# A change to a kernel

A Trainium2 kernel in raw Bass. Each change is traced through the code before it is run; then its result is given, and at the end why.

## The inputs

From the reference program:

~~~python
kernel_name = 'mk_lm_tower_d1_tok_ids256_r4_4b3253'
~~~

The reference program's inputs, by name, type and shape:

~~~text
x: int32 [64, 256]
L0_tok_emb: float32 [50257, 64]
L0_tok_W: float32 [64, 64, 9]
L0_tok_b: float32 [64]
L0_attn_kw1: float32 [64, 64]
L0_attn_kb1: float32 [64]
L0_attn_kw2: float32 [32, 64]
L0_attn_kb2: float32 [32]
L0_attn_qw1: float32 [64, 64]
L0_attn_qb1: float32 [64]
L0_attn_qw2: float32 [32, 64]
L0_attn_qb2: float32 [32]
L0_attn_vw: float32 [64, 64]
L0_attn_vb: float32 [64]
L0_ffn_W1: float32 [64, 256]
L0_ffn_b1: float32 [256]
L0_ffn_Wg: float32 [256, 8]
L0_ffn_bg: float32 [8]
L0_ffn_Wd: float32 [8, 256, 64]
L0_ffn_bd: float32 [8, 64]
~~~

## The kernel

This version passes the check below.

~~~python
import numpy as np
import concourse.bass as bass
from concourse import mybir
from contextlib import ExitStack
fp32 = mybir.dt.float32
fp32r = mybir.dt.float32r
int32 = mybir.dt.int32
ALU = mybir.AluOpType
ACT = mybir.ActivationFunctionType
AX = mybir.AxisListType.X
P = 128
BATCH, SEQ = 64, 256
D = 64
VOCAB, KSIZE = 50257, 9
REACH = KSIZE // 2
PHASES = 32
HIDDEN, EXPERTS = 256, 8
EPS = 1e-5
TOKENS = BATCH * SEQ
TILES = TOKENS // P
GT = 8
GROUPS = TILES // GT
HALF = GT // 2 * P
WINDOW = KSIZE * D
BLOCKS = (WINDOW + P - 1) // P
EDGE = 2 * REACH
LAST_START = VOCAB - KSIZE
WIN_COLS = WINDOW + 2 * EDGE + 1
TAIL = WIN_COLS - (BLOCKS - 1) * P
PI_BELOW = float(np.nextafter(np.float32(np.pi), np.float32(0)))
LAG_CONV, LAG_FEATURES, LAG_ATTEND, LAG_FFN = 0, 1, 2, 3
ITERATIONS = GROUPS + LAG_FFN
BANK_JOBS = {
    0: [("window0", 0), ("window2", 0), ("window4", 0), ("window6", 0), ("window8", 0)],
    1: [("window1", 0), ("window3", 0), ("window5", 0), ("window7", 0), ("window9", 0)],
    2: [("retrieved", 2), ("down_bias", 3), ("conv", 0)],
    3: [("retrieved_tok", 2), ("weights_ch", 3), ("conv_tok", 0)],
    4: [("ffn_in0", 3), ("up0", 3), ("up2", 3), ("attn_in0", 1), ("hidden0", 1), ("gate", 3), ("value0", 1),
        ("phase_k", 1)],
    5: [("ffn_in1", 3), ("up1", 3), ("up3", 3), ("attn_in1", 1), ("hidden1", 1), ("gate_tok", 3), ("value1", 1),
        ("phase_q", 1)],
    6: [("scores0_early", 2), ("scores1_early", 2), ("expert0", 3), ("expert2", 3), ("expert4", 3), ("expert6", 3)],
    7: [("scores0_late", 2), ("scores1_late", 2), ("expert1", 3), ("expert3", 3), ("expert5", 3), ("expert7", 3)],
}
BANK_OF = {job: bank for bank, jobs in BANK_JOBS.items() for job, _ in jobs}
def jobs_before(job, i, groups):
    jobs = BANK_JOBS[BANK_OF[job]]
    count, reached = 0, False
    for name, lag in jobs:
        reached = reached or name == job
        if isinstance(i, int):
            count += min(max(i - lag, 0), groups)
            if not reached and 0 <= i - lag < groups:
                count += 1
        else:
            count += -lag + (0 if reached else 1)
    return count if isinstance(i, int) else i * len(jobs) + count
class Chain:
    def __init__(self, engine, sem, group, steps, done=0):
        self.engine, self.sem, self.base, self.steps, self.n = engine, sem, group * steps, steps, done
    def __call__(self, instruction):
        self.n += 1
        instruction.then_inc(self.sem, 1)
        self.engine.wait_ge(self.sem, self.base + self.n)
    def end(self):
        assert self.n == self.steps
def over_last(ap, n):
    return ap.unsqueeze(2).broadcast_to([ap.shape[0], ap.shape[1], n])
def build(nc, x, emb, conv_w, conv_b, kw1, kb1, kw2, kb2, qw1, qb1, qw2, qb2, vw, vb,
          w1, b1, wg, bg, wd, bd, out, groups=GROUPS):
    iterations = groups + LAG_FFN
    tiles = groups * GT
    with ExitStack() as ctx:
        def sb(name, shape, dt=fp32):
            return ctx.enter_context(nc.sbuf_tensor(name, shape, dt))
        def sem(name):
            return ctx.enter_context(nc.semaphore(name))
        ident = sb("ident", [P, P])
        mask = sb("mask", [P, 3 * P])
        norm = sb("norm", [P, 3 * P])
        priority = sb("priority", [P, EXPERTS])
        edge_ids = sb("edge_ids", [P, 2 * EDGE])
        conv_wt = sb("conv_wt", [P, BLOCKS, D])
        conv_rows = sb("conv_rows", [D, KSIZE, D])
        edge_rows = sb("edge_rows", [2 * (EDGE + KSIZE), D])
        edge_cols = sb("edge_cols", [D, 2 * (EDGE + KSIZE)])
        edge_diff = sb("edge_diff", [D, KSIZE, 2 * EDGE])
        kq_raw = sb("kq_raw", [P, P])
        kq_hi = sb("kq_hi", [P, P], fp32r)
        kq_lo = sb("kq_lo", [P, P], fp32r)
        v_raw = sb("v_raw", [P, 3 * D])
        v_parts = sb("v_parts", [P, 4 * D], fp32r)
        up_raw = sb("up_raw", [P, HIDDEN])
        up_hi = sb("up_hi", [P, HIDDEN], fp32r)
        up_lo = sb("up_lo", [P, HIDDEN], fp32r)
        down_hi = sb("down_hi", [P, 2, EXPERTS * D], fp32r)
        down_lo = sb("down_lo", [P, 2, EXPERTS * D], fp32r)
        phase_k_w = sb("phase_k_w", [P, D])
        phase_q_w = sb("phase_q_w", [P, D])
        gate_w = sb("gate_w", [P, 2, D])
        down_b = sb("down_b", [GT * EXPERTS, GT * D])
        hidden_b = sb("hidden_b", [P, 1])
        phase_k_b = sb("phase_k_b", [P, 1])
        phase_q_b = sb("phase_q_b", [P, 1])
        v_b = sb("v_b", [P, D])
        up_b = sb("up_b", [P, 2])
        gate_b = sb("gate_b", [P, 1])
        fold = sb("fold", [P, 1])
        sin_scale = sb("sin_scale", [P, 1])
        sin_shift = sb("sin_shift", [P, 1])
        minus_half = sb("minus_half", [P, GT])
        x_rows = sb("x_rows", [P, P], int32)
        x_float = sb("x_float", [P, P])
        x_edge = sb("x_edge", [P, TILES])
        x_start_f = sb("x_start_f", [P, TILES])
        x_start = sb("x_start", [P, TILES], int32)
        start8 = sb("start8", [P, GT], int32)
        h_all = sb("h_all", [P, TILES, D])
        window = sb("window", [P, GT, WIN_COLS])
        window_t = sb("window_t", [P, BLOCKS, GT * P])
        conv_ch = sb("conv_ch", [P, HALF])
        sums = {s: sb(f"sums{s}", [P, GT]) for s in (1, 2)}
        neg_mean = {s: sb(f"neg_mean{s}", [P, GT]) for s in (1, 2)}
        variance = {s: sb(f"variance{s}", [P, GT]) for s in (1, 2)}
        rstd = {s: sb(f"rstd{s}", [P, GT]) for s in (1, 2)}
        centred = {s: sb(f"centred{s}", [P, GT, D]) for s in (1, 2)}
        squares = sb("squares", [P, GT, D])
        normed = {s: sb(f"normed{s}", [P, GT, 2, D]) for s in (1, 2)}
        normed_t = {s: sb(f"normed_t{s}", [P, GT * P], fp32r) for s in (1, 2)}
        hidden = sb("hidden", [P, GT * P])
        turn = {s: sb(f"turn_{s}", [P, HALF]) for s in "kq"}
        folded = {s: sb(f"folded_{s}", [P, HALF]) for s in "kq"}
        feature_k = sb("feature_k", [P, HALF])
        feature_q = sb("feature_q", [P, 2, HALF])
        value_hi = sb("value_hi", [P, GT, D])
        value = sb("value", [P, GT, D])
        attn = sb("attn", [P, 2, 2, 3 * P])
        retrieved = sb("retrieved", [P, HALF])
        act = sb("act", [P, 2, GT * P])
        act_hi = sb("act_hi", [P, 2, GT * P], fp32r)
        act_lo = sb("act_lo", [P, 2, GT * P], fp32r)
        logits_ch = sb("logits_ch", [P, HALF])
        top = sb("top", [P, GT])
        below = sb("below", [P, GT, EXPERTS])
        ranked = sb("ranked", [P, GT, EXPERTS])
        first = sb("first", [P, GT])
        chosen = sb("chosen", [P, GT, EXPERTS])
        exps = sb("exps", [P, GT, EXPERTS])
        total = sb("total", [P, GT])
        top_prob = sb("top_prob", [P, GT])
        weight = sb("weight", [P, 2 * GT, EXPERTS])
        weight_ch = sb("weight_ch", [GT * EXPERTS, P])
        picked = sb("picked", [P, GT, EXPERTS * D])
        down_raw = picked[:, 0:2, :]
        add4 = sb("add4", [P, 2, 4 * D])
        add2 = sb("add2", [P, 2, 2 * D])
        expert_out = sb("expert_out", [P, GT, D])
        base = sb("base", [P, GT, D])
        result = sb("result", [P, GT, D])
        carrier = sb("carrier", [P, 1])
        warm = sb("warm", [P, 1])
        bank = [ctx.enter_context(nc.psum_tensor(f"bank{b}", [P, 512], fp32)) for b in range(8)]
        full = [sem(f"bank{b}_full") for b in range(8)]
        free = [sem(f"bank{b}_free") for b in range(8)]
        s_x = sem("s_x")
        s_conv_w = sem("s_conv_w")
        s_edge_rows = sem("s_edge_rows")
        s_loads = sem("s_loads")
        s_const = sem("s_const")
        s_row_const = sem("s_row_const")
        s_ident = sem("s_ident")
        s_zero = sem("s_zero")
        s_norm = sem("s_norm")
        s_sqrt = sem("s_sqrt")
        s_setup_pe = sem("s_setup_pe")
        s_x_float = sem("s_x_float")
        s_edge_cols = sem("s_edge_cols")
        s_edge_diff = sem("s_edge_diff")
        s_conv_ready = sem("s_conv_ready")
        s_weights_ready = sem("s_weights_ready")
        gathered = [sem(f"gathered{h}") for h in range(2)]
        gather_ready = sem("gather_ready")
        window_cols = sem("window_cols")
        rstd_ready = {s: sem(f"rstd_ready{s}") for s in (1, 2)}
        normed_ready = {s: sem(f"normed_ready{s}") for s in (1, 2)}
        folded_ready = sem("folded_ready")
        feature_ready = sem("feature_ready")
        split_hi = sem("split_hi")
        value_part = sem("value_part")
        wait_carried = sem("wait_carried")
        split_ready = sem("split_ready")
        expert_sum = sem("expert_sum")
        exps_ready = sem("exps_ready")
        weight_ready = sem("weight_ready")
        result_ready = sem("result_ready")
        stored = sem("stored")
        chain_ln = {s: sem(f"chain_ln{s}") for s in (1, 2)}
        chain_soft = sem("chain_soft")
        chain_adds = sem("chain_adds")
        chain_setup = sem("chain_setup")
        LN_STEPS, SOFT_STEPS, ADD_STEPS, SETUP_STEPS = 8, 6, 8, 10
        ZEROED, CONSTS_EARLY, CONSTS, LOADS = 6, 7, 9, 38
        block = ctx.enter_context(nc.Block())
        def emit(body):
            def program(eng):
                lead = LAG_FFN + 1
                for i in range(lead):
                    body(eng, i)
                if groups - 1 > lead:
                    with eng.Fori(lead, groups - 1) as i:
                        body(eng, i)
                for i in range(max(groups - 1, lead), iterations):
                    body(eng, i)
            return program
        def runs(i, lag):
            return not isinstance(i, int) or 0 <= i - lag < groups
        def windows_first(i):
            return isinstance(i, int) and i < LAG_FFN
        def wait_full(eng, job, i):
            eng.wait_ge(full[BANK_OF[job]], jobs_before(job, i, groups) + 1)
        def wait_free(eng, job, i):
            n = jobs_before(job, i, groups)
            if not isinstance(n, int) or n > 0:
                eng.wait_ge(free[BANK_OF[job]], n)
        def wait_taken(eng, job, i):
            eng.wait_ge(free[BANK_OF[job]], jobs_before(job, i, groups) + 1)
        def tiles_of(ap, g):
            return ap[:, bass.ds(g * GT, GT), :]
        def by_half(b):
            return bank[b][:, :].rearrange("p (s h d) -> p h s d", h=2, d=D)
        @block.sync
        def _(sp):
            n_rows = tiles
            sp.dma_start(x_rows[0:n_rows, :], x.rearrange("(t p) -> t p", p=P)[0:n_rows, :]).then_inc(s_x, 16)
            k = EDGE + KSIZE
            sp.dma_start(edge_rows[0:EDGE, :], emb[0:1, :].broadcast_to([EDGE, D])).then_inc(s_edge_rows, 16)
            sp.dma_start(edge_rows[EDGE:k, :], emb[0:KSIZE, :]).then_inc(s_edge_rows, 16)
            sp.dma_start(edge_rows[k:k + KSIZE, :], emb[LAST_START:VOCAB, :]).then_inc(s_edge_rows, 16)
            sp.dma_start(edge_rows[k + KSIZE:2 * k, :],
                         emb[VOCAB - 1:VOCAB, :].broadcast_to([EDGE, D])).then_inc(s_edge_rows, 16)
            whole = (BLOCKS - 1) * P
            sp.dma_start(conv_wt[:, 0:BLOCKS - 1, :],
                         conv_w[0:whole, :].rearrange("(k p) o -> p k o", p=P)).then_inc(s_conv_w, 16)
            sp.dma_start(conv_wt[0:D, BLOCKS - 1, :], conv_w[whole:WINDOW, :]).then_inc(s_conv_w, 16)
            sp.dma_start(conv_wt[TAIL - 1:TAIL, BLOCKS - 1, :],
                         conv_b.rearrange("(a o) -> a o", a=1)).then_inc(s_conv_w, 16)
            sp.dma_start(conv_rows[:, :, :], conv_w.rearrange("(k p) o -> p k o", p=D)).then_inc(s_conv_w, 16)
            sp.wait_ge(s_zero, ZEROED)
            loads = []
            for r in (0, D):
                loads += [(kq_raw[r:r + D, 0:D], kw1), (kq_raw[r:r + D, D:P], qw1), (v_raw[r:r + D, 0:D], vw), (up_raw[r:r + D, :], w1)]
            for c in (0, PHASES):
                loads += [(phase_k_w[0:D, c:c + PHASES], kw2), (phase_q_w[D:P, c:c + PHASES], qw2)]
            loads += [(gate_w[:, :, 0:EXPERTS], wg.rearrange("(k p) e -> p k e", p=P))]
            wd_v = wd.rearrange("e (k p) d -> k p e d", p=P)
            for c in range(2):
                loads += [(down_raw[:, c, :].rearrange("p (e d) -> p e d", e=EXPERTS), wd_v[c])]
            for t in range(GT):
                loads += [(down_b[t * EXPERTS:(t + 1) * EXPERTS, t * D:(t + 1) * D], bd)]
            def column(v):
                return v.rearrange("(p a) -> p a", a=1)
            loads += [(hidden_b[0:D, :], column(kb1)), (hidden_b[D:P, :], column(qb1)),
                      (v_b[:, :], vb.rearrange("(a d) -> a d", a=1).broadcast_to([P, D])),
                      (gate_b[0:EXPERTS, :], column(bg)), (gate_b[D:D + EXPERTS, :], column(bg)),
                      (up_b[:, 0:1], column(b1[0:P])), (up_b[:, 1:2], column(b1[P:HIDDEN]))]
            for r in range(0, P, PHASES):
                loads += [(phase_k_b[r:r + PHASES, :], column(kb2)), (phase_q_b[r:r + PHASES, :], column(qb2))]
            assert len(loads) == LOADS
            for dst, src in loads:
                sp.dma_start(dst, src).then_inc(s_loads, 16)
            def store(eng, i):
                if runs(i, LAG_FFN):
                    g = i - LAG_FFN
                    eng.wait_ge(result_ready, g + 1)
                    dst = out.rearrange("(t p) d -> p t d", p=P)[:, bass.ds(g * GT, GT), :]
                    eng.dma_start(dst, result[:, :, :]).then_inc(stored, 16)
            emit(store)(sp)
            sp.wait_ge(stored, 16 * groups)
        @block.gpsimd
        def _(pool):
            G = nc.gpsimd
            G.memset(ident[:, :], 0.0).then_inc(s_ident, 1)
            pool.wait_ge(s_ident, 1)
            G.affine_select(out=ident[:, :], in_=ident[:, :], compare_op=ALU.not_equal, fill=1.0, base=0,
                            pattern=[[-1, P]], channel_multiplier=1).then_inc(s_ident, 1)
            for tile in (v_raw, phase_k_w, phase_q_w, gate_w, gate_b, down_b):
                ap = tile[:, :, :] if len(tile.shape) == 3 else tile[:, :]
                G.memset(ap, 0.0).then_inc(s_zero, 1)
            G.iota(edge_ids[:, 0:EDGE], pattern=[[1, EDGE]], base=-REACH, channel_multiplier=0,
                   allow_small_or_imprecise_dtypes=True).then_inc(s_const, 1)
            G.iota(edge_ids[:, EDGE:2 * EDGE], pattern=[[1, EDGE]], base=VOCAB - REACH, channel_multiplier=0,
                   allow_small_or_imprecise_dtypes=True).then_inc(s_const, 1)
            G.iota(priority[:, :], pattern=[[-1, EXPERTS]], base=EXPERTS, channel_multiplier=0,
                   allow_small_or_imprecise_dtypes=True).then_inc(s_const, 1)
            G.memset(window[:, :, WIN_COLS - 1:WIN_COLS], 1.0).then_inc(s_const, 1)
            G.memset(minus_half[:, :], -0.5).then_inc(s_const, 1)
            G.memset(weight[:, :, :], 0.0).then_inc(s_const, 1)
            G.memset(feature_q[:, :, :], 0.0).then_inc(s_const, 1)
            G.iota(norm[:, :], pattern=[[PHASES, 3 * P]], base=PHASES, channel_multiplier=0,
                   allow_small_or_imprecise_dtypes=True).then_inc(s_norm, 1)
            pool.wait_ge(s_norm, 1)
            G.iota(norm[:, 2 * P:3 * P], pattern=[[PHASES, P]], base=PHASES * (P + 1), channel_multiplier=0,
                   allow_small_or_imprecise_dtypes=True).then_inc(s_norm, 1)
            def gather(eng, g, half, i=None):
                if i is not None:
                    wait_full(eng, f"window{BLOCKS * half + BLOCKS - 1}", i)
                    eng.wait_ge(gather_ready, g + 1)
                    if not isinstance(g, int) or g > 1 or half > 0:
                        eng.wait_ge(wait_carried, 2 * (g - 1) + half)
                    G.tensor_tensor(carrier[:, :], minus_half[:, 0:1], minus_half[:, 0:1], ALU.add)\
                        .then_inc(wait_carried, 1)
                for t in range(4 * half, 4 * half + 4):
                    eng.indirect_dma_start(
                        out=window[:, t, 0:WINDOW], out_offset=None, in_=emb,
                        in_offset=bass.IndirectOffsetOnAxis(ap=start8[:, t:t + 1], axis=0),
                    ).then_inc(gathered[half], 16)
            pool.wait_ge(gather_ready, 1)
            gather(pool, 0, 0)
            gather(pool, 0, 1)
            pool.wait_ge(s_norm, 3)
            G.affine_select(out=mask[:, 0:2 * P], in_=mask[:, 0:2 * P], compare_op=ALU.is_ge, fill=0.0, base=0,
                            pattern=[[1, 2 * P]], channel_multiplier=-1).then_inc(s_const, 1)
            G.affine_select(out=mask[:, 2 * P:3 * P], in_=mask[:, 2 * P:3 * P], compare_op=ALU.is_ge, fill=0.0,
                            base=0, pattern=[[1, P]], channel_multiplier=-1).then_inc(s_const, 1)
            def inverse_root(eng, s, g):
                eng.wait_ge(chain_ln[s], g * LN_STEPS + 6)
                G.tensor_tensor(rstd[s][:, :], variance[s][:, :], minus_half[:, :], ALU.pow)\
                    .then_inc(rstd_ready[s], 1)
            def body(eng, i):
                attend, ffn, more = runs(i, LAG_ATTEND), runs(i, LAG_FFN), runs(i + 1, LAG_CONV)
                g = i - LAG_FFN
                chain = Chain(eng, chain_adds, g, ADD_STEPS)
                def add_pair(pair, before_last=None):
                    two = slice(2 * pair, 2 * pair + 2)
                    wait_taken(eng, f"expert{2 * pair + 1}", i)
                    chain(G.tensor_tensor(add4[:, :, :], picked[:, two, 0:4 * D], picked[:, two, 4 * D:8 * D],
                                          ALU.add))
                    chain(G.tensor_tensor(add2[:, :, :], add4[:, :, 0:2 * D], add4[:, :, 2 * D:4 * D], ALU.add))
                    last = G.tensor_tensor(expert_out[:, two, :], add2[:, :, 0:D], add2[:, :, D:2 * D], ALU.add)
                    if pair == GT // 2 - 1:
                        last.then_inc(expert_sum, 1)
                if more:
                    gather(eng, i + 1, 0, i)
                if attend:
                    inverse_root(eng, 2, i - LAG_ATTEND)
                if more:
                    gather(eng, i + 1, 1, i)
                if ffn:
                    add_pair(0)
                    add_pair(1)
                if runs(i, LAG_CONV):
                    inverse_root(eng, 1, i)
                if ffn:
                    add_pair(2)
                    add_pair(3)
                    chain.end()
                    eng.wait_ge(expert_sum, g + 1)
                    wait_taken(eng, "down_bias", i)
                    if not isinstance(g, int) or g > 0:
                        eng.wait_ge(stored, 16 * g)
                    G.tensor_tensor(result[:, :, :], expert_out[:, :, :], base[:, :, :], ALU.add)\
                        .then_inc(result_ready, 1)
            emit(body)(pool)
        @block.scalar
        def _(sc):
            S = nc.scalar
            sc.wait_ge(s_norm, 2)
            S.activation(norm[:, :], norm[:, :], ACT.Sqrt).then_inc(s_sqrt, 1)
            sc.wait_ge(s_edge_cols, 1)
            S.activation(edge_cols[:, :], bank[7][0:D, 0:2 * (EDGE + KSIZE)], ACT.Copy).then_inc(s_edge_cols, 1)
            sc.wait_ge(s_row_const, 12)
            def copy_out(eng, dst, job, i):
                wait_full(eng, job, i)
                S.activation(dst, bank[BANK_OF[job]][:, :], ACT.Copy).then_inc(free[BANK_OF[job]], 1)
            def copy_window(eng, n, i):
                half, k = divmod(n, BLOCKS)
                rows = P if k < BLOCKS - 1 else TAIL
                job = f"window{n}"
                wait_full(eng, job, i)
                S.activation(window_t[0:rows, k, half * HALF:(half + 1) * HALF], bank[BANK_OF[job]][0:rows, :],
                             ACT.Copy).then_inc(free[BANK_OF[job]], 1)
            def body(eng, i):
                conv, features, attend, ffn = (runs(i, lag) for lag in
                                               (LAG_CONV, LAG_FEATURES, LAG_ATTEND, LAG_FFN))
                def halves(ap, half):
                    return ap[:, half * HALF:(half + 1) * HALF]
                def windows(*which):
                    for n in which:
                        if conv:
                            copy_window(eng, n, i)
                def later_windows(*which):
                    if not windows_first(i):
                        windows(*which)
                if isinstance(i, int) and i == LAG_FEATURES:
                    eng.wait_ge(s_loads, 16 * LOADS)
                if windows_first(i):
                    windows(*range(2 * BLOCKS))
                if ffn:
                    g = i - LAG_FFN
                    for half in range(2):
                        copy_out(eng, halves(normed_t[2], half), f"ffn_in{half}", i)
                if ffn:
                    for n in range(4):
                        half, part = divmod(n, 2)
                        job = f"up{n}"
                        if n == 2:
                            later_windows(0, 1)
                        wait_full(eng, job, i)
                        S.activation(act[:, part, half * HALF:(half + 1) * HALF], bank[BANK_OF[job]][:, :],
                                     ACT.Gelu, bias=up_b[:, part:part + 1]).then_inc(free[BANK_OF[job]], 1)
                else:
                    later_windows(0, 1)
                later_windows(2)
                if features:
                    for half in range(2):
                        copy_out(eng, halves(normed_t[1], half), f"attn_in{half}", i)
                if attend:
                    copy_out(eng, retrieved[:, :], "retrieved", i)
                if features:
                    for half in range(2):
                        job = f"hidden{half}"
                        wait_full(eng, job, i)
                        S.activation(halves(hidden, half), bank[BANK_OF[job]][:, :],
                                     ACT.Tanh, bias=hidden_b[:, 0:1]).then_inc(free[BANK_OF[job]], 1)
                later_windows(3)
                if ffn:
                    S.activation(warm[:, :], sin_shift[:, :], ACT.Exp)
                    wait_full(eng, "gate", i)
                    S.activation(logits_ch[:, :], bank[4][:, :], ACT.Identity, bias=gate_b[:, 0:1])\
                        .then_inc(free[4], 1)
                later_windows(4, 5)
                if ffn:
                    eng.wait_ge(chain_soft, g * SOFT_STEPS + 2)
                    S.activation(exps[:, :, :], below[:, :, :], ACT.Exp).then_inc(exps_ready, 1)
                later_windows(6, 7, 8, 9)
                if ffn:
                    wait_full(eng, "weights_ch", i)
                    S.activation(weight_ch[:, :], bank[3][0:GT * EXPERTS, 0:P], ACT.Copy).then_inc(free[3], 1)
                if features:
                    for s, bias in (("k", phase_k_b), ("q", phase_q_b)):
                        job = f"phase_{s}"
                        wait_full(eng, job, i)
                        S.activation(turn[s][:, :], bank[BANK_OF[job]][:, :], ACT.Tanh, bias=bias[:, 0:1])\
                            .then_inc(free[BANK_OF[job]], 1)
                    def sine(dst, s, rows):
                        S.activation(dst, folded[s][rows, :], ACT.Sin, scale=sin_scale[rows, 0:1],
                                     bias=sin_shift[rows, 0:1]).then_inc(feature_ready, 1)
                    g = i - LAG_FEATURES
                    eng.wait_ge(folded_ready, 2 * g + 1)
                    sine(feature_k[:, :], "k", slice(0, P))
                    eng.wait_ge(folded_ready, 2 * g + 2)
                    for half in range(2):
                        rows = slice(half * D, (half + 1) * D)
                        sine(feature_q[rows, half, :], "q", rows)
                S.activation(warm[:, :], sin_shift[:, :], ACT.Gelu)
                if conv:
                    copy_out(eng, conv_ch[:, :], "conv", i)
                    wait_full(eng, "conv_tok", i)
                    S.activation(tiles_of(h_all, i).rearrange("p (h s) d -> p h s d", h=2), by_half(3),
                                 ACT.Copy).then_inc(free[3], 1)
            emit(body)(sc)
        @block.vector
        def _(dve):
            V = nc.vector
            link = Chain(dve, chain_setup, 0, SETUP_STEPS)
            for q in range(4):
                rows = slice(32 * q, 32 * q + 32)
                cosine = q % 2 == 0
                V.memset(fold[rows, :], -1.0 if cosine else 1.0).then_inc(s_row_const, 1)
                V.memset(sin_scale[rows, :], -PI_BELOW if cosine else PI_BELOW).then_inc(s_row_const, 1)
                V.memset(sin_shift[rows, :], float(np.pi / 2) if cosine else 0.0).then_inc(s_row_const, 1)
            dve.wait_ge(s_x, 16)
            V.tensor_copy(x_float[0:tiles, :], x_rows[0:tiles, :]).then_inc(s_x_float, 1)
            dve.wait_ge(s_x_float, 1)
            link(V.tensor_scalar(x_float[0:tiles, :], x_float[0:tiles, :], float(-REACH),
                                 float(VOCAB + REACH - 1), ALU.max, ALU.min))
            dve.wait_ge(s_setup_pe, 1)
            link(V.tensor_copy(x_edge[:, 0:tiles], bank[6][:, 0:tiles]))
            link(V.tensor_scalar(x_start_f[:, 0:tiles], x_edge[:, 0:tiles], float(-REACH), 0.0, ALU.add, ALU.max))
            link(V.tensor_scalar(x_start_f[:, 0:tiles], x_start_f[:, 0:tiles], float(LAST_START), None, ALU.min))
            link(V.tensor_copy(x_start[:, 0:tiles], x_start_f[:, 0:tiles]))
            def prepare_starts(g):
                V.tensor_copy(start8[:, :], x_start[:, bass.ds(g * GT, GT)]).then_inc(gather_ready, 1)
            def prepare_edges(g):
                V.tensor_tensor(window[:, :, WINDOW:WINDOW + 2 * EDGE],
                                over_last(x_edge[:, bass.ds(g * GT, GT)], 2 * EDGE),
                                edge_ids[:, :].unsqueeze(1).broadcast_to([P, GT, 2 * EDGE]),
                                ALU.is_equal).then_inc(window_cols, 1)
            prepare_starts(0)
            dve.wait_ge(s_const, CONSTS_EARLY)
            prepare_edges(0)
            dve.wait_ge(s_sqrt, 1)
            V.reciprocal(mask[:, :], norm[:, :]).then_inc(s_norm, 1)
            dve.wait_ge(s_edge_cols, 2)
            k = EDGE + KSIZE
            for j in range(KSIZE):
                V.tensor_tensor(edge_diff[:, j, 0:EDGE], edge_cols[:, j:j + EDGE],
                                edge_cols[:, EDGE + j:EDGE + j + 1].broadcast_to([D, EDGE]),
                                ALU.subtract).then_inc(s_edge_diff, 1)
                V.tensor_tensor(edge_diff[:, j, EDGE:2 * EDGE], edge_cols[:, k + 1 + j:k + 1 + j + EDGE],
                                edge_cols[:, k + j:k + j + 1].broadcast_to([D, EDGE]),
                                ALU.subtract).then_inc(s_edge_diff, 1)
            dve.wait_ge(s_setup_pe, 3)
            V.tensor_copy(conv_wt[D:D + 2 * EDGE, BLOCKS - 1, :], bank[6][D:D + 2 * EDGE, 0:D])\
                .then_inc(s_conv_ready, 1)
            dve.wait_ge(s_const, CONSTS)
            dve.wait_ge(s_row_const, 12)
            def split_feature_weights():
                dve.wait_ge(s_loads, 16 * LOADS)
                link(V.tensor_copy(kq_hi[:, :], kq_raw[:, :]))
                V.tensor_tensor(kq_lo[:, :], kq_raw[:, :], kq_hi[:, :].bitcast(fp32), ALU.subtract)\
                    .then_inc(s_weights_ready, 1)
                link(V.tensor_copy(v_parts[:, 0:D], v_raw[:, 0:D]))
                V.tensor_copy(v_parts[:, 2 * D:4 * D], v_raw[:, D:3 * D]).then_inc(s_weights_ready, 1)
                V.tensor_tensor(v_parts[:, D:2 * D], v_raw[:, 0:D], v_parts[:, 0:D].bitcast(fp32), ALU.subtract)\
                    .then_inc(s_weights_ready, 1)
            def split_ffn_weights():
                link(V.tensor_copy(up_hi[:, :], up_raw[:, :]))
                V.tensor_tensor(up_lo[:, :], up_raw[:, :], up_hi[:, :].bitcast(fp32), ALU.subtract)\
                    .then_inc(s_weights_ready, 1)
                for c in range(2):
                    link(V.tensor_copy(down_hi[:, c, :], down_raw[:, c, :]))
                    V.tensor_tensor(down_lo[:, c, :], down_raw[:, c, :], down_hi[:, c, :].bitcast(fp32),
                                    ALU.subtract).then_inc(s_weights_ready, 1)
                link.end()
            def norm_centre(eng, s, g):
                chain = Chain(eng, chain_ln[s], g, LN_STEPS)
                h = tiles_of(h_all, g)
                chain(V.tensor_reduce(sums[s][:, :], h, axis=AX, op=ALU.add))
                chain(V.tensor_scalar(neg_mean[s][:, :], sums[s][:, :], -1.0 / D, None, ALU.mult))
                chain(V.tensor_tensor(centred[s][:, :, :], h, over_last(neg_mean[s][:, :], D), ALU.add))
                return chain
            def norm_variance(s, chain):
                chain(V.tensor_tensor(squares[:, :, :], centred[s][:, :, :], centred[s][:, :, :], ALU.mult))
                chain(V.tensor_reduce(sums[s][:, :], squares[:, :, :], axis=AX, op=ALU.add))
                chain(V.tensor_scalar(variance[s][:, :], sums[s][:, :], 1.0 / D, EPS, ALU.mult, ALU.add))
            def norm_apply(eng, s, g):
                chain = Chain(eng, chain_ln[s], g, LN_STEPS, done=6)
                eng.wait_ge(rstd_ready[s], g + 1)
                chain(V.tensor_tensor(squares[:, :, :], centred[s][:, :, :], over_last(rstd[s][:, :], D), ALU.mult))
                hi, lo = normed[s][:, :, 0, :], normed[s][:, :, 1, :]
                chain(V.tensor_copy(hi.bitcast(fp32r), squares[:, :, :]))
                V.tensor_tensor(lo, squares[:, :, :], hi, ALU.subtract).then_inc(normed_ready[s], 1)
                chain.end()
            def expert(eng, t, i):
                job = f"expert{t}"
                g = i - LAG_FFN
                if t == 0:
                    eng.wait_ge(weight_ready, g + 1)
                    if not isinstance(g, int) or g > 0:
                        eng.wait_ge(expert_sum, g)
                wait_full(eng, job, i)
                V.tensor_tensor(picked[:, t, :].rearrange("p (e d) -> p e d", e=EXPERTS),
                                bank[BANK_OF[job]][:, :].rearrange("p (e d) -> p e d", e=EXPERTS),
                                over_last(weight[:, t, :], D), ALU.mult).then_inc(free[BANK_OF[job]], 1)
            def body(eng, i):
                conv, features, attend, ffn = (runs(i, lag) for lag in
                                               (LAG_CONV, LAG_FEATURES, LAG_ATTEND, LAG_FFN))
                def picks(*which):
                    for t in which:
                        if ffn:
                            expert(eng, t, i)
                def mask_scores(seq, part):
                    cols, at = (SEQ, 0) if part == "early" else (P, SEQ)
                    job = f"scores{seq}_{part}"
                    b = BANK_OF[job]
                    wait_full(eng, job, i)
                    V.tensor_tensor(attn[:, seq, :, at:at + cols],
                                    bank[b][:, 0:2 * cols].rearrange("p (h c) -> p h c", h=2),
                                    mask[:, at:at + cols].unsqueeze(1).broadcast_to([P, 2, cols]),
                                    ALU.mult).then_inc(free[b], 1)
                def values():
                    if features:
                        for n in range(2):
                            job = f"value{n}"
                            wait_full(eng, job, i)
                            parts = bank[BANK_OF[job]][:, :].rearrange("p (t a d) -> p t a d", t=4, a=2)
                            four = slice(4 * n, 4 * n + 4)
                            V.tensor_tensor(value_hi[:, four, :], parts[:, :, 0, :],
                                            v_b[:, :].unsqueeze(1).broadcast_to([P, 4, D]), ALU.add)\
                                .then_inc(value_part, 1)
                            eng.wait_ge(value_part, 2 * (i - LAG_FEATURES) + n + 1)
                            V.tensor_tensor(value[:, four, :], value_hi[:, four, :], parts[:, :, 1, :], ALU.add)\
                                .then_inc(free[BANK_OF[job]], 1)
                def act_part(ap, n):
                    half, part = divmod(n, 2)
                    return ap[:, part, half * HALF:(half + 1) * HALF]
                def split_high(*which):
                    for n in which:
                        if ffn:
                            wait_taken(eng, f"up{n}", i)
                            V.tensor_copy(act_part(act_hi, n), act_part(act, n)).then_inc(split_hi, 1)
                def split_low(*which):
                    for n in which:
                        if ffn:
                            eng.wait_ge(split_hi, (i - LAG_FFN) * 4 + n + 1)
                            V.tensor_tensor(act_part(act_lo, n), act_part(act, n), act_part(act_hi, n).bitcast(fp32),
                                            ALU.subtract).then_inc(split_ready, 1)
                if attend:
                    mask_scores(0, "early")
                if runs(i + 1, LAG_CONV):
                    eng.wait_ge(gathered[1], 64 * (i + 1))
                    prepare_starts(i + 1)
                if isinstance(i, int) and i == LAG_FEATURES:
                    split_feature_weights()
                if features:
                    norm_apply(eng, 1, i - LAG_FEATURES)
                if isinstance(i, int) and i == LAG_FEATURES:
                    split_ffn_weights()
                if attend:
                    mask_scores(0, "late")
                    mask_scores(1, "early")
                    mask_scores(1, "late")
                split_high(0, 1)
                split_low(0)
                split_high(2)
                split_low(1)
                split_high(3)
                split_low(2)
                if not ffn:
                    values()
                if attend:
                    wait_full(eng, "retrieved_tok", i)
                    h = tiles_of(h_all, i - LAG_ATTEND).rearrange("p (h s) d -> p h s d", h=2)
                    V.tensor_tensor(h, h, by_half(3), ALU.add).then_inc(free[3], 1)
                    wait_taken(eng, "retrieved_tok", i)
                split_low(3)
                if attend:
                    ln = norm_centre(eng, 2, i - LAG_ATTEND)
                if ffn:
                    g = i - LAG_FFN
                    wait_full(eng, "gate_tok", i)
                    chain = Chain(eng, chain_soft, g, SOFT_STEPS)
                    logits = by_half(5)[:, :, :, 0:EXPERTS]
                    chain(V.tensor_reduce(top[:, :].rearrange("p (h s) -> p h s", h=2), logits, axis=AX, op=ALU.max))
                    chain(V.tensor_tensor(
                        below[:, :, :].rearrange("p (h s) e -> p h s e", h=2), logits,
                        top[:, :].rearrange("p (h s) -> p h s", h=2).unsqueeze(3)
                        .broadcast_to([P, 2, 4, EXPERTS]), ALU.subtract))
                    V.scalar_tensor_tensor(ranked[:, :, :], below[:, :, :], 0.0,
                                           priority[:, :].unsqueeze(1).broadcast_to([P, GT, EXPERTS]),
                                           ALU.is_equal, ALU.mult).then_inc(free[5], 1)
                if ffn:
                    wait_taken(eng, "gate_tok", i)
                    chain(V.tensor_reduce(first[:, :], ranked[:, :, :], axis=AX, op=ALU.max))
                    chain(V.tensor_tensor(chosen[:, :, :], ranked[:, :, :], over_last(first[:, :], EXPERTS),
                                          ALU.is_equal))
                if ffn:
                    values()
                if ffn:
                    eng.wait_ge(exps_ready, g + 1)
                    chain(V.tensor_reduce(total[:, :], exps[:, :, :], axis=AX, op=ALU.add))
                    chain(V.reciprocal(top_prob[:, :], total[:, :]))
                    V.tensor_tensor(weight[:, 0:GT, :], chosen[:, :, :], over_last(top_prob[:, :], EXPERTS),
                                    ALU.mult).then_inc(weight_ready, 1)
                    chain.end()
                picks(0)
                if attend:
                    norm_variance(2, ln)
                picks(1, 2)
                if runs(i + 1, LAG_CONV):
                    wait_full(eng, "window9", i)
                    prepare_edges(i + 1)
                if features:
                    for s in "kq":
                        wait_taken(eng, f"phase_{s}", i)
                        V.scalar_tensor_tensor(folded[s][:, :], turn[s][:, :], fold[:, 0:1], turn[s][:, :],
                                               ALU.mult, ALU.max).then_inc(folded_ready, 1)
                if ffn:
                    wait_full(eng, "down_bias", i)
                    if not isinstance(g, int) or g > 0:
                        eng.wait_ge(result_ready, g)
                    V.tensor_tensor(base[:, :, :], tiles_of(h_all, g),
                                    bank[2][:, :].rearrange("p (t d) -> p t d", t=GT), ALU.add)\
                        .then_inc(free[2], 1)
                picks(3, 4)
                if attend:
                    norm_apply(eng, 2, i - LAG_ATTEND)
                picks(5)
                if conv:
                    wait_taken(eng, "conv_tok", i)
                picks(6)
                if conv:
                    ln = norm_centre(eng, 1, i)
                    norm_variance(1, ln)
                picks(7)
            emit(body)(dve)
        @block.tensor
        def _(pe):
            T = nc.tensor
            pe.wait_ge(s_ident, 2)
            pe.wait_ge(chain_setup, 1)
            T.transpose(bank[6][:, 0:tiles], x_float[0:tiles, :], ident[0:tiles, 0:tiles]).then_inc(s_setup_pe, 1)
            k = 2 * (EDGE + KSIZE)
            pe.wait_ge(s_edge_rows, 64)
            T.transpose(bank[7][0:D, 0:k], edge_rows[:, :], ident[0:k, 0:k]).then_inc(s_edge_cols, 1)
            pe.wait_ge(s_conv_w, 64)
            pe.wait_ge(s_edge_diff, 2 * KSIZE)
            pe.wait_ge(chain_setup, 2)
            for j in range(KSIZE):
                last = T.matmul(bank[6][D:D + 2 * EDGE, 0:D], edge_diff[:, j, :], conv_rows[:, j, :],
                                start=(j == 0), stop=(j == KSIZE - 1))
            last.then_inc(s_setup_pe, 2)
            def token_to_channel(src, job, i):
                half = int(job[-1])
                wait_free(pe, job, i)
                for s in range(4):
                    last = T.transpose(bank[BANK_OF[job]][:, s * P:(s + 1) * P],
                                       src[:, 4 * half + s, :, :].rearrange("p a d -> p (a d)"), ident[:, :])
                last.then_inc(full[BANK_OF[job]], 1)
            def channel_to_token(src, job, i):
                wait_free(pe, job, i)
                for s in range(4):
                    last = T.transpose(bank[BANK_OF[job]][:, s * P:(s + 1) * P], src[:, s * P:(s + 1) * P],
                                       ident[:, :])
                last.then_inc(full[BANK_OF[job]], 1)
            def window_transpose(n, i):
                half, k = divmod(n, BLOCKS)
                if k == 0:
                    pe.wait_ge(gathered[half], 64 * (i + 1))
                if n == 4:
                    pe.wait_ge(window_cols, i + 1)
                job = f"window{n}"
                cols = slice(k * P, min((k + 1) * P, WIN_COLS))
                rows = cols.stop - cols.start
                wait_free(pe, job, i)
                for s in range(4):
                    last = T.transpose(bank[BANK_OF[job]][0:rows, s * P:(s + 1) * P],
                                       window[:, 4 * half + s, cols], ident[:, :])
                last.then_inc(full[BANK_OF[job]], 1)
            def by_halves(job, weights, src, i, k_rows=(P,)):
                b = BANK_OF[job]
                wait_free(pe, job, i)
                for k, rows in enumerate(k_rows):
                    for half in range(2):
                        last = T.matmul(bank[b][half * D:(half + 1) * D, :], weights(k)[0:rows, :],
                                        src(k)[0:rows, half * HALF:(half + 1) * HALF],
                                        start=(k == 0), stop=(k == len(k_rows) - 1))
                last.then_inc(full[b], 1)
            def two_parts(out_ap, hi, lo, src):
                T.matmul(out_ap, hi, src, start=True, stop=False)
                return T.matmul(out_ap, lo, src, start=False, stop=True)
            def expert(t, i):
                job = f"expert{t}"
                b = BANK_OF[job]
                pe.wait_ge(split_ready, (i - LAG_FFN) * 4 + (2 if t < 4 else 4))
                wait_free(pe, job, i)
                cols = slice(t * P, (t + 1) * P)
                products = [(act_hi, down_hi), (act_hi, down_lo), (act_lo, down_hi)]
                for k in range(2):
                    for n, (a, w) in enumerate(products):
                        last = T.matmul(bank[b][:, :], a[:, k, cols], w[:, k, :],
                                        start=(k == 0 and n == 0), stop=(k == 1 and n == 2))
                last.then_inc(full[b], 1)
            def body(eng, i):
                conv, features, attend, ffn = (runs(i, lag) for lag in
                                               (LAG_CONV, LAG_FEATURES, LAG_ATTEND, LAG_FFN))
                def windows(*which):
                    for n in which:
                        if conv:
                            window_transpose(n, i)
                def later_windows(*which):
                    if not windows_first(i):
                        windows(*which)
                def experts(*which):
                    for t in which:
                        if ffn:
                            expert(t, i)
                def scores(seq, part):
                    job = f"scores{seq}_{part}"
                    b = BANK_OF[job]
                    first = seq * SEQ + (P if part == "late" else 0)
                    n = (seq + 1) * SEQ - first
                    wait_free(eng, job, i)
                    T.matmul(bank[b][:, 0:2 * n].rearrange("p (h c) -> p h c", h=2),
                             feature_k[:, first:first + P], feature_q[:, :, first:first + n],
                             start=True, stop=True).then_inc(full[b], 1)
                def retrieve():
                    wait_free(eng, "retrieved", i)
                    for seq in range(2):
                        wait_taken(eng, f"scores{seq}_late", i)
                        for part in range(2):
                            for half in range(2):
                                last = T.matmul(
                                    bank[2][half * D:(half + 1) * D, seq * SEQ + part * P:(seq + 1) * SEQ],
                                    value[:, 4 * half + 2 * seq + part, :],
                                    attn[:, seq, half, (0 if part == 0 else SEQ):SEQ + part * P],
                                    start=(part == 0), stop=(part == 1), skip_group_check=True)
                    last.then_inc(full[2], 1)
                def up(*which):
                    for n in which:
                        if ffn:
                            half, part = divmod(n, 2)
                            job = f"up{n}"
                            wait_taken(eng, f"ffn_in{half}", i)
                            wait_free(eng, job, i)
                            cols = slice(part * P, (part + 1) * P)
                            two_parts(bank[BANK_OF[job]][:, :], up_hi[:, cols], up_lo[:, cols],
                                      normed_t[2][:, half * HALF:(half + 1) * HALF])\
                                .then_inc(full[BANK_OF[job]], 1)
                def values(half):
                    if features:
                        job = f"value{half}"
                        b = BANK_OF[job]
                        wait_free(eng, job, i)
                        for s in range(4):
                            cols = slice((4 * half + s) * P, (4 * half + s + 1) * P)
                            n = 2 * P if s < 3 else P
                            last = T.matmul(bank[b][:, s * P:s * P + n], normed_t[1][:, cols], v_parts[:, 0:n],
                                            start=True, stop=True)
                        last.then_inc(full[b], 1)
                if windows_first(i):
                    windows(*range(2 * BLOCKS))
                if ffn:
                    if isinstance(i, int) and i == LAG_FFN:
                        eng.wait_ge(s_weights_ready, 6)
                    eng.wait_ge(normed_ready[2], i - LAG_FFN + 1)
                    token_to_channel(normed[2], "ffn_in0", i)
                    token_to_channel(normed[2], "ffn_in1", i)
                later_windows(0)
                if attend:
                    eng.wait_ge(feature_ready, 3 * (i - LAG_ATTEND) + 3)
                    scores(0, "early")
                up(0, 1)
                later_windows(1)
                if attend:
                    scores(0, "late")
                up(2, 3)
                if attend:
                    scores(1, "early")
                later_windows(2)
                if features:
                    g = i - LAG_FEATURES
                    if isinstance(g, int) and g == 0:
                        eng.wait_ge(s_weights_ready, 3)
                        eng.wait_ge(s_loads, 16 * LOADS)
                    eng.wait_ge(normed_ready[1], g + 1)
                    token_to_channel(normed[1], "attn_in0", i)
                    token_to_channel(normed[1], "attn_in1", i)
                if attend:
                    scores(1, "late")
                    retrieve()
                if features:
                    for half in range(2):
                        job = f"hidden{half}"
                        wait_taken(eng, f"attn_in{half}", i)
                        wait_free(eng, job, i)
                        two_parts(bank[BANK_OF[job]][:, :], kq_hi[:, :], kq_lo[:, :],
                                  normed_t[1][:, half * HALF:(half + 1) * HALF])\
                            .then_inc(full[BANK_OF[job]], 1)
                later_windows(3)
                if attend:
                    wait_taken(eng, "retrieved", i)
                    channel_to_token(retrieved, "retrieved_tok", i)
                if ffn:
                    wait_taken(eng, "up3", i)
                    by_halves("gate", lambda k: gate_w[:, k, :], lambda k: act[:, k, :], i, (P, P))
                later_windows(4, 5)
                if ffn:
                    wait_taken(eng, "gate", i)
                    channel_to_token(logits_ch, "gate_tok", i)
                values(0)
                later_windows(6, 7)
                values(1)
                experts(0)
                later_windows(8, 9)
                experts(1)
                if ffn:
                    eng.wait_ge(weight_ready, i - LAG_FFN + 1)
                    wait_free(eng, "weights_ch", i)
                    T.transpose(bank[3][:, 0:P], weight[:, :, :].rearrange("p t e -> p (t e)"),
                                ident[:, :]).then_inc(full[3], 1)
                experts(2)
                if features:
                    wait_taken(eng, "hidden1", i)
                    by_halves("phase_k", lambda k: phase_k_w[:, :], lambda k: hidden[:, :], i)
                    by_halves("phase_q", lambda k: phase_q_w[:, :], lambda k: hidden[:, :], i)
                if ffn:
                    wait_taken(eng, "weights_ch", i)
                    wait_free(eng, "down_bias", i)
                    T.matmul(bank[2][:, :], weight_ch[:, :], down_b[:, :], start=True, stop=True)\
                        .then_inc(full[2], 1)
                experts(3, 4)
                if conv:
                    if isinstance(i, int) and i == 0:
                        eng.wait_ge(s_conv_ready, 1)
                    wait_taken(eng, "window8", i)
                    wait_taken(eng, "window9", i)
                    by_halves("conv", lambda k: conv_wt[:, k, :], lambda k: window_t[:, k, :], i,
                              (P,) * (BLOCKS - 1) + (TAIL,))
                experts(5)
                if conv:
                    wait_taken(eng, "conv", i)
                    channel_to_token(conv_ch, "conv_tok", i)
                experts(6, 7)
            emit(body)(pe)
    return nc
def kernel(**inputs):
    import numpy as _np
    import concourse.bacc as _bacc
    from concourse import mybir as _mybir
    from concourse.bass_utils import run_bass_kernel_spmd as _run
    def t(name):
        return _np.ascontiguousarray(_np.transpose(_np.asarray(inputs[name])))
    def plain(name):
        return _np.ascontiguousarray(_np.asarray(inputs[name]))
    conv_w = _np.asarray(inputs["L0_tok_W"])
    arrays = {
        "x": plain("x").reshape(-1),
        "emb": plain("L0_tok_emb"),
        "conv_w": _np.ascontiguousarray(_np.transpose(conv_w, (2, 1, 0))).reshape(WINDOW, D),
        "conv_b": plain("L0_tok_b"),
        "kw1": t("L0_attn_kw1"), "kb1": plain("L0_attn_kb1"), "kw2": t("L0_attn_kw2"), "kb2": plain("L0_attn_kb2"),
        "qw1": t("L0_attn_qw1"), "qb1": plain("L0_attn_qb1"), "qw2": t("L0_attn_qw2"), "qb2": plain("L0_attn_qb2"),
        "vw": t("L0_attn_vw"), "vb": plain("L0_attn_vb"),
        "w1": plain("L0_ffn_W1"), "b1": plain("L0_ffn_b1"), "wg": plain("L0_ffn_Wg"), "bg": plain("L0_ffn_bg"),
        "wd": plain("L0_ffn_Wd"), "bd": plain("L0_ffn_bd"),
    }
    nc = _bacc.Bacc("TRN2", target_bir_lowering=False, num_devices=1)
    args = [nc.dram_tensor(f"in_{n}", a.shape, _mybir.dt.from_np(a.dtype), kind="ExternalInput").ap()
            for n, a in arrays.items()]
    out = nc.dram_tensor("out_h", (TOKENS, D), _mybir.dt.float32, kind="ExternalOutput").ap()
    build(nc, *args, out)
    r = _run(nc, [{f"in_{n}": a for n, a in arrays.items()}], core_ids=[0])
    return r.results[0]["out_h"].reshape(BATCH, SEQ, D)
~~~

## The check

Each version is built for the chip and then run in the instruction-level simulator with its race detector on. The run must end, and the outputs must be finite and agree with the reference within bounds. A version can fail by a data race, a semaphore race, a deadlock, NaN or inf, wrong values, a read of memory that it has not written, or a refusal by the build. The simulator fills memory that was never written with NaN and refuses most reads of bytes that still belong to an earlier tile. The race detector takes semaphore waits and drains, with what follows from them, as order. Queue order serves between TensorE's matmuls and transposes, except in the row-tile case below; on another engine it does not order a compute instruction's write after an earlier compute instruction's read, whatever the distance. It also counts as data races, when nothing orders them, two engines on one PSUM bank and 32-partition quadrant, reads included; two matmuls from different row tiles of one tiling mode into one bank and quadrant; and two Pool instructions in which different Q7 cores both read or both write the same 16 partitions, the cores being counted from each operand's start partition. A wait on an engine's compute instruction covers its earlier compute instructions. Most reads of SBUF or PSUM bytes last written under another tensor's name are refused, padding included.

## Change 1, to the kernel above

~~~diff
--- before.py
+++ after.py
@@ -598,9 +598,6 @@
                                             ALU.subtract).then_inc(split_ready, 1)
                 if attend:
                     mask_scores(0, "early")
-                if runs(i + 1, LAG_CONV):
-                    eng.wait_ge(gathered[1], 64 * (i + 1))
-                    prepare_starts(i + 1)
                 if isinstance(i, int) and i == LAG_FEATURES:
                     split_feature_weights()
                 if features:
@@ -679,9 +676,13 @@
                 picks(5)
                 if conv:
                     wait_taken(eng, "conv_tok", i)
+                if runs(i + 1, LAG_CONV):
+                    eng.wait_ge(gathered[1], 64 * (i + 1))
+                    prepare_starts(i + 1)
+                if conv:
+                    ln = norm_centre(eng, 1, i)
                 picks(6)
                 if conv:
-                    ln = norm_centre(eng, 1, i)
                     norm_variance(1, ln)
                 picks(7)
             emit(body)(dve)
~~~

### Trace

1. The diff, in order.
 - First hunk: in the vector `body`, `eng.wait_ge(gathered[1], 64 * (i + 1))` and `prepare_starts(i + 1)` leave their place after `mask_scores(0, "early")`. Touched: `start8`, `x_start`, semaphores `gathered[1]` and `gather_ready`.
 - Second hunk: the same pair reappears after `wait_taken(eng, "conv_tok", i)`, and `norm_centre(eng, 1, i)` moves ahead of `picks(6)`. Touched: `sums[1]`, `neg_mean[1]`, `centred[1]`, `chain_ln[1]`, bank 6 for `expert6`.

2. Who consumes `gather_ready`? Pool's `gather(eng, i + 1, half, i)` does `eng.wait_ge(gather_ready, g + 1)` with g = i + 1, so body i needs the value i + 2. The only increment is in `prepare_starts`: one in setup, then one per vector body. Hence body i's own `prepare_starts(i + 1)` supplies the value that Pool's body i waits for, at its very first gather.

3. Body 0 by hand. Setup leaves `gather_ready` = 1, and Pool issues `gather(pool, 0, 0)` and `gather(pool, 0, 1)`. Vector body 0 has neither features nor attend; it waits for `window9`, runs `prepare_edges(1)`, then waits for `conv_tok`. PE and Scalar produce those without Pool's body 0: the window transposes need `gathered` >= 64 (set by the setup gathers) and `window_cols` >= 1. Then `gathered[1]` >= 64 holds and `gather_ready` becomes 2. Pool's body 0 passes both gathers, and its `inverse_root(eng, 1, 0)` waits for `chain_ln[1]` >= 6, which `norm_centre` and `norm_variance` reach. `rstd_ready[1]` becomes 1.

4. Body 1. Vector reaches `norm_apply(eng, 1, 0)`, needing `rstd_ready[1]` >= 1, given by Pool's body 0. It goes on through the features work to the moved pair: `gathered[1]` >= 128 is supplied by Pool's body 0 gather of group 1. `gather_ready` becomes 3. Pool's body 1 needs 3 for group 2 and proceeds; attend is false there, so no `inverse_root(eng, 2, ...)` is involved. `inverse_root(eng, 1, 1)` gives `rstd_ready[1]` = 2.

5. Body 2, the first with attend (`LAG_ATTEND` = 2). Does Pool reach `inverse_root(eng, 2, 0)`? Its order is `gather(eng, i + 1, 0, i)`, then `inverse_root(eng, 2, i - LAG_ATTEND)`. The gather has g = 3 and waits for `gather_ready` >= 4. The value is 3 until Vector's body 2 runs `prepare_starts(3)`.

6. Does Vector's body 2 reach it? Before the moved lines it now meets `norm_centre(eng, 2, 0)`, `norm_variance(2, ln)` and then `norm_apply(eng, 2, 0)`, which begins with `eng.wait_ge(rstd_ready[2], g + 1)`, needing 1. The only increment of `rstd_ready[2]` is Pool's `inverse_root` with s = 2, still behind the gather of step 5. Vector waits for `rstd_ready[2]` = 1, Pool for `gather_ready` = 4, and each supply lies behind the other's wait. Both waits are in straight program order on their engines; the Trainium skill's engine overview gives each engine its own instruction stream and synchronization only by semaphores. No other increment of either semaphore exists.

7. Can a condition remove the cycle? With `GROUPS` = 128 / 8 = 16, `runs(3, LAG_CONV)` is true, so `more` holds at i = 2; attend holds as 0 <= 0 < 16. Before the change, the pair sat ahead of `norm_apply(eng, 2, ...)`, so `gather_ready` rose first. The cycle is therefore created by the move.

8. Remaining places. `start8` is still rewritten only after `gathered[1]` >= 64 * (i + 1), the same guard as before, so the overwrite brings no new hazard. `norm_centre(eng, 1, i)` ahead of `picks(6)` still follows `wait_taken(eng, "conv_tok", i)`, which covers Scalar's write of `h_all`. Its three chain steps still precede `norm_variance`, so the `chain_ln[1]` counts stay 1 to 6. `expert6` and `expert7` wait on `full` only, untouched by the swap.

9. Weighing: the cycle at body 2 is certain on every schedule, and bodies 0 and 1 show no earlier fault. Sync then never sees `result_ready` reach 1, so no output is stored. The forecast is a deadlock: Vector at `rstd_ready[2]`, Pool at `gather_ready`, the other engines stalling behind them.

Verdict before the run: it deadlocks (chance of passing: 2 in 100).

### Result

The version deadlocked.

~~~text
DeadlockException: Deadlock detected!
simulate(): machine quiescent with 20 timeline(s) still parked — deadlock:
  core 0 I-101: parked on SemWait { wait: SyncWait { sync_type: semaphore, id: 149, ant_name: Some("result_ready"), wait_mode: sem_ge_imm, wait_value: Some(1), wait_reg: None }, receive_overhead_ns: 0 }
  core 0 I-1217: parked on SemWait { wait: SyncWait { sync_type: semaphore, id: 137, ant_name: Some("rstd_ready2"), wait_mode: sem_ge_imm, wait_value: Some(1), wait_reg: None }, receive_overhead_ns: 7 }
  core 0 I-2302: parked on SemWait { wait: SyncWait { sync_type: semaphore, id: 139, ant_name: Some("normed_ready2"), wait_mode: sem_ge_imm, wait_value: Some(1), wait_reg: None }, receive_overhead_ns: 12 }
  core 0 I-250: parked on SemWait { wait: SyncWait { sync_type: semaphore, id: 134, ant_name: Some("gather_ready"), wait_mode: sem_ge_imm, wait_value: Some(4), wait_reg: None }, receive_overhead_ns: 8 }
  core 0 I-716: parked on SemWait { wait: SyncWait { sync_type: semaphore, id: 104, ant_name: Some("bank4_full"), wait_mode: sem_ge_imm, wait_value: Some(9), wait_reg: None }, receive_overhead_ns: 8 }
[cut]
~~~

## Trying a fix

Step 6 found this cycle: the message parks waits for `rstd_ready2` at 1 and `gather_ready` at 4. `prepare_starts(3)` must precede `norm_apply(eng, 2, 0)` on Vector. Placing it directly before that call keeps the delay; the `norm_centre` move is sound and stays.

~~~diff
--- before.py
+++ after.py
@@ -672,4 +672,7 @@
                         .then_inc(free[2], 1)
                 picks(3, 4)
+                if runs(i + 1, LAG_CONV):
+                    eng.wait_ge(gathered[1], 64 * (i + 1))
+                    prepare_starts(i + 1)
                 if attend:
                     norm_apply(eng, 2, i - LAG_ATTEND)
@@ -677,7 +680,4 @@
                 if conv:
                     wait_taken(eng, "conv_tok", i)
-                if runs(i + 1, LAG_CONV):
-                    eng.wait_ge(gathered[1], 64 * (i + 1))
-                    prepare_starts(i + 1)
                 if conv:
                     ln = norm_centre(eng, 1, i)
~~~

Body i needs only the gathers of Pool's body i - 1 to raise `gather_ready` to i + 2; Pool then reaches `inverse_root(eng, 2, ...)` before Vector waits for it. Experts 0 to 4 and `down_bias` need only Pool results of earlier bodies. The risk is an ordering that the early `gathered[1]` wait gave silently, but the `window9` wait and the per-bank waits cover the reuses. The `chain_ln[1]` counts do not change, so a pass is likely. Chance of passing: 93 in 100.

The patched version passed the check.

The run confirms that the cycle is gone and that `norm_centre` may stay ahead of `picks(6)`; the patched version was not run on a chip. The patch cures the fault and gives up the pair's place after `picks(5)` and the `conv_tok` wait. "must precede `norm_apply(eng, 2, 0)`" is too strong: moving Pool's `inverse_root(eng, 2, i - LAG_ATTEND)` ahead of its first gather would also open the cycle, though no run tested it. "before Vector waits for it" names an order that nothing enforces: Vector may reach its wait for `rstd_ready[2]` first, and what matters is that Pool's increment no longer lies behind that wait. "needs only the gathers of Pool's body i - 1" is loose too: body 0 uses the setup gathers, and in later bodies Vector also passes waits on other Pool results of earlier bodies, such as `rstd_ready[1]`.

## Why change 1 failed

Two engines hang when each waits for an increment that lies behind the other's wait. The rule comes from the code's waits and from the Trainium skill's overview: engines have separate instruction streams and synchronize only through semaphores. Before the change, the pair's place after `mask_scores(0, "early")` protected these lines. A chip would hang too, since the cycle depends on no timing (not run).

The trace in hindsight. Steps 5 and 6 decided it. One slip, harmless: step 2 says "one in setup, then one per vector body", but `if runs(i + 1, LAG_CONV)` holds only for bodies 0 to 14, so bodies 15 to 18 add none and the total is 16. The first result settles that bodies 0 and 1 get through, as steps 3 and 4 traced. It does not test step 8's claims for the moved `norm_centre` in later bodies; the patched version keeps that move and passed, which bears them out. The trace named no second fault, and the last run showed none.

To carry over. When a semaphore's increment is moved later in an engine's loop body, list every wait it now sits behind, and check whether the engine that feeds each such wait must first pass, itself or through a further engine, a wait that needs the moved increment, starting at the first trip where all the lagged stages involved run.
